# A change to a kernel

A Trainium2 kernel in raw Bass. Each change is traced through the code before it is run; then its result is given, and at the end why.

## The inputs

From the reference program:

~~~python
kernel_name = 'mk_cond_seq_d1_seqx_r2_8b4419'
_drawn_inputs = setup_inputs
def setup_inputs(seed: int=0):
    np.random.seed(seed)
    _w = jnp.asarray
    def _rec_inputs():
        import jax
        import jax.numpy as jnp
        _rk = jax.random.key(seed)
        x = -0.0003929 + 0.9999 * jax.random.normal(jax.random.fold_in(_rk, 1), (4, 1024, 512), jnp.float32)
        _lenS = 1024 - jax.random.randint(jax.random.fold_in(_rk, 7), (4,), 0, max(1, 1024 // 4) + 1, jnp.int32)
        _lenS2 = 1024 - jax.random.randint(jax.random.fold_in(_rk, 8), (4,), 0, max(1, 1024 // 4) + 1, jnp.int32)
        cond_256 = -0.0209273 + 1.04763 * jax.random.normal(jax.random.fold_in(_rk, 11), (4, 128), jnp.float32)
        return (x, cond_256)
    x, cond_256 = _rec_inputs()
    def _L0_cond_setup():
        import jax, jax.numpy as jnp
        import numpy as np
        EPS = 1e-06
        def act_quant(x):
            scale = 127.0 / jnp.clip(jnp.max(jnp.abs(x), axis=-1, keepdims=True), 1e-05, None)
            return jnp.clip(jnp.round(x * scale), -128.0, 127.0) / scale
        def weight_quant(w):
            scale = 1.0 / jnp.clip(jnp.mean(jnp.abs(w)), 1e-05, None)
            return jnp.clip(jnp.round(w * scale), -1.0, 1.0) / scale
        key = jax.random.key(seed)
        k0, k1, k2, k3, k4 = jax.random.split(key, 5)
        B, S, D, FF, C = (4, 2048, 512, 2048, 128)
        return {'x': jax.random.normal(k0, (B, S, D), jnp.float32), 'cond': jax.random.normal(k1, (B, C), jnp.float32), 'norm_w': jax.random.normal(k2, (D, C), jnp.float32) * 0.02, 'up_w': jax.random.normal(k3, (2 * FF, D), jnp.float32) * 0.02, 'down_w': jax.random.normal(k4, (D, FF), jnp.float32) * 0.02}
    _L0_cond_all = _L0_cond_setup()
    _L0_cond_in = {k: v for k, v in _L0_cond_all.items() if k in ('norm_w', 'up_w', 'down_w')}
    del _L0_cond_all
    return {'x': x, 'cond_256': cond_256, 'L0_cond_norm_w': _L0_cond_in['norm_w'], 'L0_cond_up_w': _L0_cond_in['up_w'], 'L0_cond_down_w': _L0_cond_in['down_w']}
def setup_inputs(seed=0):
    import zlib
    import numpy as np
    out = dict(_drawn_inputs(seed))
    spreads = {}
    factors = {}
    for name, (base, spread) in spreads.items():
        noise = np.random.default_rng([zlib.crc32(name.encode()), seed]).standard_normal(out[name].shape)
        drawn = base * np.exp(spread * noise) if base else spread * noise
        out[name] = jnp.asarray(drawn.astype(out[name].dtype))
    for name, factor in factors.items():
        out[name] = (out[name] * factor).astype(out[name].dtype)
    return out
~~~

## The kernel

This version passes the check below. Lines that stand in the diff are not repeated here, as marked.

~~~python
from contextlib import ExitStack
import concourse.bass as bass
from concourse import mybir
P = 128
ALU = mybir.AluOpType
ACT = mybir.ActivationFunctionType
F32 = mybir.dt.float32
I32 = mybir.dt.int32
FP16 = mybir.dt.float16
BF16 = mybir.dt.bfloat16
AX = mybir.AxisListType
RADD = bass.bass_isa.ReduceOp.add
RMAX = bass.bass_isa.ReduceOp.max
ROUND = 1.5 * 2.0 ** 23
EXPONENT = 0x7F800000
RSQRT_SEED = 0x5F3759DF
W_TOP = 2.0 ** 14
X_TOP = 2.0 ** 10
EPS = 1e-6
QMAX = 127.0
CLIP = 1e-5
def bass_cond_norm_geglu_bitlinear(
    nc: bass.Bass,
    x_rows: bass.AP,
    x_cols: bass.AP,
    cond_t: bass.AP,
    norm_t: bass.AP,
    up_t: bass.AP,
    down_t: bass.AP,
    out: bass.AP,
):
    T, D = x_rows.shape
    NB, _, cols = x_cols.shape
    C, B = cond_t.shape
    J = up_t.shape[0]
    KT = D // P
    TB = T // NB
    TT = TB // P
    WJ = 2 * KT * P
# ... lines 40 to 45 stand in the diff
    out = out.rearrange("(b p i) d -> b p (i d)", p=P, i=TT)
    ds = bass.ds
    with ExitStack() as ctx:
        def sb(name, shape, dt):
            return ctx.enter_context(nc.sbuf_tensor(name, shape, dt))
        def sem(name):
            return ctx.enter_context(nc.semaphore(name))
        w_hi = sb("w_hi", [P, J * WJ], FP16)
# ... lines 54 to 61 stand in the diff
        x_hi = sb("x_hi", [P, 2 * KT * TB], FP16)
        x_lo = sb("x_lo", [P, 2 * KT * TB], FP16)
        g = sb("g", [P, 2, TB], F32)
        h = sb("h", [P, J * TB], F32)
        h_max = sb("h_max", [P, TB], F32)
        scaled = sb("scaled", [P, 2, TB], F32)
# ... lines 68 to 74 stand in the diff
        cs = sb("cs", [P, KT * B], F32)
        cs_unscale = sb("cs_unscale", [P, 1], F32)
        peak = sb("peak", [P, 2], F32)
        peak_all = sb("peak_all", [P, 2], F32)
        p2 = sb("p2", [P, 2], F32)
        p2_inv = sb("p2_inv", [P, 2], F32)
        w_scale = sb("w_scale", [P, 2], F32)
        sumsq = sb("sumsq", [P, TT], F32)
        ms = sb("ms", [P, TT], F32)
        rs = sb("rs", [P, TT], F32)
        rs_t = sb("rs_t", [P, TT], F32)
        row_max = sb("row_max", [P, TT], F32)
        row_rec = sb("row_rec", [P, TT], F32)
        row_scale = sb("row_scale", [P, TT], F32)
        dequant = sb("dequant", [P, TT], F32)
        d_sums = sb("d_sums", [P, ND], F32)
        d_sum = sb("d_sum", [P, 1], F32)
        d_total = sb("d_total", [P, 1], F32)
        d_mean = sb("d_mean", [P, 1], F32)
        d_scale = sb("d_scale", [P, 1], F32)
        ident = sb("ident", [P, P], F32)
        ps_u = ctx.enter_context(nc.psum_tensor("ps_u", [P, 4, 512], F32))
        ps_y = ctx.enter_context(nc.psum_tensor("ps_y", [P, 2, 512], F32))
        ps_m = ctx.enter_context(nc.psum_tensor("ps_m", [P, 512], F32))
# ... lines 99 to 106 stand in the diff
        cs_matmul = sem("cs_matmul")
        cs_step = sem("cs_step")
        cs_peak = sem("cs_peak")
        cs_peak_all = sem("cs_peak_all")
        w_peak = sem("w_peak")
        w_peak_all = sem("w_peak_all")
        w_step = sem("w_step")
        w_scaled = sem("w_scaled")
        w_hi_ready = sem("w_hi_ready")
        w_ready = sem("w_ready")
        d_summed = sem("d_summed")
        d_sum_ready = sem("d_sum_ready")
        d_total_ready = sem("d_total_ready")
        d_step = sem("d_step")
        d_scale_ready = sem("d_scale_ready")
        d_pass = sem("d_pass")
        dw_ready = sem("dw_ready")
        sumsq_ready = sem("sumsq_ready")
        rs_step = sem("rs_step")
        rs_ready = sem("rs_ready")
        rs_rows = sem("rs_rows")
        xn_ready = sem("xn_ready")
        x_hi_ready = sem("x_hi_ready")
        x_lo_ready = sem("x_lo_ready")
        val_ready = sem("val_ready")
        gate_ready = sem("gate_ready")
        g_ready = sem("g_ready")
        h_abs_ready = sem("h_abs_ready")
        h_ready = sem("h_ready")
        h_max_ready = sem("h_max_ready")
        max_rows = sem("max_rows")
        row_step = sem("row_step")
        scale_ready = sem("scale_ready")
        dequant_ready = sem("dequant_ready")
        scale_rows = sem("scale_rows")
        scaled_ready = sem("scaled_ready")
# ... lines 143 to 160 stand in the diff
            def store_y(b):
                for i in range(TT):
                    sp.wait_ge(y_done, b * TT + i + 1)
# ... lines 164 to 192 stand in the diff
                store_y(b - 2)
            store_y(NB - 2)
            store_y(NB - 1)
# ... lines 196 to 218 stand in the diff
                    pe.wait_ge(h_ready, n - 1)
                up_half(b, j, s, 0)
            def turn_max(b):
                pe.wait_ge(h_max_ready, (b + 1) * J)
                if not isinstance(b, int) or b < NB - 1:
                    pe.wait_ge(xn_ready, (b + 2) * KT)
                else:
                    pe.wait_ge(xn_ready, NB * KT)
                for i in range(TT):
                    last = pe.transpose(ps_m[:, i * P:(i + 1) * P], h_max[:, i * P:(i + 1) * P], ident[:])
                last.then_inc(max_rows, 1)
            def spread_scale(b):
                pe.wait_ge(scale_ready, b + 1)
                for i in range(TT):
                    last = pe.transpose(ps_s[:, i * P:(i + 1) * P], row_scale[:, i:i + 1].to_broadcast([P, P]), ident[:])
                last.then_inc(scale_rows, 1)
            def spread_rs(b):
                pe.wait_ge(rs_ready, b + 1)
                if not isinstance(b, int) or b >= 2:
                    pe.wait_ge(scale_ready, b - 1)
                for i in range(TT):
                    last = pe.transpose(ps_m[:, i * P:(i + 1) * P], rs[:, i:i + 1].to_broadcast([P, P]), ident[:])
                last.then_inc(rs_rows, 1)
            def down(b, i):
                if i >= 2:
                    pe.wait_ge(y_done, b * TT + i - 1)
                for j in range(J):
                    last = pe.matmul(ps_y[:, i % 2, :], q[:, j * TB + i * P:j * TB + (i + 1) * P],
# ... lines 247 to 255 stand in the diff
                if not first:
                    spread_scale(b - 1)
                gate(b, 1, 1, first, first)
                val(b, 1, 1, first)
                with pe.Fori(1, 4) as i:
                    for s in range(2):
                        gate(b, 2 * i + s, s, prep=first)
                        val(b, 2 * i + s, s)
                if not last:
                    spread_rs(b + 1)
                if not first:
                    pe.wait_ge(q_ready, b * J)
                    pe.wait_ge(dw_ready, ND)
                for i in range(4):
                    gate(b, 8 + i, i % 2, prep=first)
                    val(b, 8 + i, i % 2)
                    if not first:
                        down(b - 1, i)
                with pe.Fori(6, 8) as i:
                    for s in range(2):
                        gate(b, 2 * i + s, s, prep=first)
                        val(b, 2 * i + s, s)
            pe.wait_ge(consts_loaded, 32)
            for kt in range(KT):
                last = pe.matmul(ps_y[:, 0, kt * B:(kt + 1) * B], norm_sb[:, kt * P:(kt + 1) * P], cond_sb[:],
                                 start=True, stop=True)
            last.then_inc(cs_matmul, 1)
            pe.wait_ge(ident_ready, 1)
            spread_rs(0)
            up_block(0, first=True)
            with pe.Fori(1, NB - 1) as b:
                up_block(b)
            up_block(NB - 1, last=True)
            turn_max(NB - 1)
            spread_scale(NB - 1)
            pe.wait_ge(h_ready, NB * J)
            for j in range(J):
                pe.wait_ge(q_ready, (NB - 1) * J + j + 1)
                for i in range(TT):
                    last = pe.matmul(ps_u[:, i, :], q[:, j * TB + i * P:j * TB + (i + 1) * P],
                                     dw[:, j * D:(j + 1) * D], start=(j == 0), stop=(j == J - 1))
                    if j == J - 1:
                        last.then_inc(y_ready, 1)
        @block.scalar
        def _(act):
            def gelu(b, j, s, first=False):
                n = b * J + j
                act.wait_ge(gate_ready, n + 1)
                if first:
                    act.wait_ge(w_scaled, 2)
                else:
                    act.wait_ge(h_max_ready, n - 1)
                act.activation(g[:, s, :], ps_u[:, 2 * s + 1, :], ACT.Gelu,
                               scale=w_unscale[:, ds(j, 1)]).then_inc(g_ready, 1)
            def absolute(b, j, s):
                act.wait_ge(h_ready, b * J + j + 1)
                act.activation(g[:, s, :], h[:, ds(j * TB, TB)], ACT.Abs).then_inc(h_abs_ready, 1)
            def squares(b):
                act.wait_ge(xr_loaded, (b + 1) * 16)
# ... lines 315 to 320 stand in the diff
                last.then_inc(sumsq_ready, 1)
            def high(b, kt):
                act.wait_ge(xn_ready, b * KT + kt + 1)
                if not isinstance(b, int) or b >= 2:
                    act.wait_ge(val_ready, (b - 1) * J)
# ... lines 326 to 373 stand in the diff
                        high(b + 1, k)
                with act.Fori(6, 8) as i:
                    for s in range(2):
                        pair(b, 2 * i + s, s)
            with act.Fori(1, NB - 1) as b:
                up_block(b)
            up_block(NB - 1, last=True)
        @block.gpsimd
        def _(pool):
            pool.memset(ident[:], 0.0).then_inc(ident_ready, 1)
            pool.wait_ge(ident_ready, 1)
            pool.affine_select(out=ident[:], in_=ident[:], compare_op=ALU.not_equal, fill=1.0, base=0,
                               pattern=[[-1, P]], channel_multiplier=1).then_inc(ident_ready, 1)
            pool.wait_ge(cs_peak, 1)
            pool.partition_all_reduce(peak_all[:, 0:1], peak[:, 0:1], P, RMAX).then_inc(cs_peak_all, 1)
            for j in range(J):
# ... lines 390 to 418 stand in the diff
                dve.tensor_scalar(a, a, 2.0 ** -100, 2.0 ** 110, ALU.max, ALU.min).then_inc(step, 1)
                dve.wait_ge(step, count + 1)
                dve.tensor_scalar(p.bitcast(I32), a.bitcast(I32), EXPONENT, None, ALU.bitwise_and).then_inc(step, 1)
                dve.wait_ge(step, count + 2)
                dve.reciprocal(pi, p).then_inc(step, 1)
                dve.wait_ge(step, count + 3)
            def weight_scale(j, slot):
                dve.wait_ge(w_peak_all, j + 1)
                power_of_two(slot, w_step, 4 * j)
                dve.tensor_scalar(w_unscale[:, ds(j, 1)], p2[:, slot:slot + 1], cs_unscale[:], None,
                                  ALU.mult).then_inc(w_step, 1)
                dve.wait_ge(w_step, 4 * j + 4)
                dve.tensor_scalar(w_scale[:, slot:slot + 1], p2_inv[:, slot:slot + 1], W_TOP, None,
                                  ALU.mult).then_inc(w_scaled, 1)
            def weight_low(j, slot):
# ... lines 434 to 440 stand in the diff
                dve.wait_ge(sumsq_ready, b + 1)
                if not isinstance(b, int) or b >= 1:
                    dve.wait_ge(rs_rows, b)
                dve.tensor_scalar(ms[:], sumsq[:], 1.0 / D, EPS, ALU.mult, ALU.add).then_inc(rs_step, 1)
                dve.wait_ge(rs_step, base + 1)
                dve.tensor_scalar(rs_t[:].bitcast(I32), ms[:].bitcast(I32), 1, None,
                                  ALU.logical_shift_right).then_inc(rs_step, 1)
                dve.wait_ge(rs_step, base + 2)
                dve.tensor_scalar(rs[:].bitcast(I32), rs_t[:].bitcast(I32), -1.0, float(RSQRT_SEED),
                                  ALU.mult, ALU.add).then_inc(rs_step, 1)
# ... lines 451 to 465 stand in the diff
                dve.wait_ge(rs_rows, b + 1)
                dve.wait_ge(xt_loaded, (b + 1) * 16)
                if kt >= 2:
                    dve.wait_ge(x_lo_ready, b * KT + kt - 1)
                elif not isinstance(b, int) or b >= 1:
                    dve.wait_ge(x_lo_ready, b * KT + kt - 1)
                dve.scalar_tensor_tensor(out=xn[:, kt % 2, :], in0=xt_raw[:, kt * TB:(kt + 1) * TB],
                                         scalar=cs[:, ds(kt * B + b // PER_B, 1)], in1=ps_m[:],
                                         op0=ALU.mult, op1=ALU.mult).then_inc(xn_ready, 1)
            def low(b, kt):
                at = ds((b % 2) * (KT * TB) + kt * TB, TB)
                dve.wait_ge(x_hi_ready, b * KT + kt + 1)
                dve.tensor_tensor(x_lo[:, at], xn[:, kt % 2, :], x_hi[:, at], ALU.subtract).then_inc(x_lo_ready, 1)
            def hidden(b, j, s, first=False):
                n = b * J + j
                at = ds(j * TB, TB)
                dve.wait_ge(val_ready, n + 1)
                dve.wait_ge(g_ready, n + 1)
                if not first:
                    dve.wait_ge(scaled_ready, n - J + 1)
                dve.scalar_tensor_tensor(out=h[:, at], in0=ps_u[:, 2 * s, :], scalar=w_unscale[:, ds(j, 1)],
                                         in1=g[:, s, :], op0=ALU.mult, op1=ALU.mult).then_inc(h_ready, 1)
            def peak_of(b, j, s, first=False):
                n = b * J + j
                dve.wait_ge(h_abs_ready, n + 1)
                if isinstance(j, int) and j == 0:
                    if not first:
                        dve.wait_ge(max_rows, b)
                    dve.tensor_copy(h_max[:], g[:, s, :]).then_inc(h_max_ready, 1)
                else:
                    dve.wait_ge(h_max_ready, n)
                    dve.tensor_tensor(h_max[:], g[:, s, :], h_max[:], ALU.max).then_inc(h_max_ready, 1)
            def row_scales(b):
                dve.wait_ge(max_rows, b + 1)
                dve.tensor_reduce(row_max[:], ps_m[:].rearrange("p (i n) -> p i n", i=TT), AX.X,
                                  ALU.max).then_inc(row_step, 1)
                dve.wait_ge(row_step, 3 * b + 1)
                dve.tensor_scalar(row_max[:], row_max[:], CLIP, None, ALU.max).then_inc(row_step, 1)
                dve.wait_ge(row_step, 3 * b + 2)
                dve.reciprocal(row_rec[:], row_max[:]).then_inc(row_step, 1)
                dve.wait_ge(row_step, 3 * b + 3)
                dve.tensor_scalar(row_scale[:], row_rec[:], QMAX, None, ALU.mult).then_inc(scale_ready, 1)
                dve.tensor_scalar(dequant[:], row_max[:], 1.0 / QMAX, d_mean[:], ALU.mult,
                                  ALU.mult).then_inc(dequant_ready, 1)
            def quantize(b, t):
                for s in range(2):
                    m = b * J + t + s
                    if isinstance(t, int) and t == 0:
                        dve.wait_ge(scale_rows, b + 1)
                    if not (isinstance(t, int) and t == 0):
                        dve.wait_ge(q_ready, m - 1)
                    dve.tensor_tensor(scaled[:, s, :], h[:, ds((t + s) * TB, TB)], ps_s[:],
                                      ALU.mult).then_inc(scaled_ready, 1)
                for s in range(2):
                    m = b * J + t + s
                    dve.wait_ge(scaled_ready, m + 1)
                    dve.tensor_scalar(q[:, ds((t + s) * TB, TB)], scaled[:, s, :], ROUND, ROUND, ALU.add,
                                      ALU.subtract).then_inc(q_ready, 1)
            def residual(b, i, bank):
                at = ds((b % XS) * (TT * D) + i * D, D)
                dve.wait_ge(y_ready, b * TT + i + 1)
                dve.wait_ge(dequant_ready, b + 1)
                dve.scalar_tensor_tensor(out=xr[:, at], in0=bank, scalar=dequant[:, i:i + 1], in1=xr[:, at],
                                         op0=ALU.mult, op1=ALU.add).then_inc(y_done, 1)
            dve.wait_ge(cs_matmul, 1)
            dve.tensor_scalar(cs_raw[:], ps_y[:, 0, 0:KT * B], 1.0, None, ALU.add).then_inc(cs_step, 1)
            dve.wait_ge(cs_step, 1)
            dve.tensor_reduce(peak[:, 0:1], cs_raw[:], AX.X, ALU.max, apply_absolute_value=True).then_inc(cs_peak, 1)
            dve.wait_ge(cs_peak_all, 1)
            power_of_two(0, cs_step, 1)
            dve.tensor_scalar(cs_unscale[:], p2[:, 0:1], 1.0 / (W_TOP * X_TOP), None, ALU.mult).then_inc(cs_step, 1)
            dve.tensor_scalar(cs[:], cs_raw[:], p2_inv[:, 0:1], X_TOP, ALU.mult, ALU.mult).then_inc(cs_step, 1)
            dve.wait_ge(cs_step, 6)
            weight_peak(0, 0)
# ... lines 540 to 583 stand in the diff
                hidden(b, 0, 0)
                quantize(b - 1, 2)
                peak_of(b, 0, 0)
                hidden(b, 1, 1)
                quantize(b - 1, 4)
                peak_of(b, 1, 1)
                with dve.Fori(1, 3) as i:
                    for s in range(2):
# ... lines 592 to 604 stand in the diff
                        norm(b + 1, k)
                        low(b + 1, k)
                    peak_of(b, 8 + k, k % 2)
                    residual(b - 1, k, ps_y[:, k % 2, :])
                with dve.Fori(6, 8) as i:
                    for s in range(2):
                        hidden(b, 2 * i + s, s)
                        peak_of(b, 2 * i + s, s)
            with dve.Fori(1, NB - 1) as b:
                up_block(b)
            up_block(NB - 1, last=True)
            row_scales(NB - 1)
            for t in range(0, J, 2):
                quantize(NB - 1, t)
            for i in range(TT):
                residual(NB - 1, i, ps_u[:, i, :])
def kernel(x, cond_256, L0_cond_norm_w, L0_cond_up_w, L0_cond_down_w):
    import numpy as _np
    import concourse.bacc as _bacc
    from concourse import mybir as _mybir
    from concourse.bass_utils import run_bass_kernel_spmd as _run
    x = _np.asarray(x)
    up, down = _np.asarray(L0_cond_up_w), _np.asarray(L0_cond_down_w)
    S0, S1, D = x.shape
    FF = down.shape[1]
    TB, KT, J = 512, D // 128, FF // 128
    rows = x.reshape(S0 * S1, D)
    laid = {
        "x_rows": rows,
        "x_cols": rows.reshape(-1, 128, TB // 128, KT, 128).transpose(0, 4, 3, 2, 1).reshape(-1, 128, KT * TB),
        "cond_t": _np.asarray(cond_256).T,
        "norm_t": _np.asarray(L0_cond_norm_w).T,
        "up_t": up.reshape(2, J, 128, KT, 128).transpose(1, 4, 0, 3, 2).reshape(J, 128, 2 * KT * 128),
        "down_t": down.reshape(D, J, 128).transpose(2, 1, 0).reshape(128, J * D),
    }
    nc = _bacc.Bacc("TRN2", target_bir_lowering=False, num_devices=1)
    arrays, args = {}, []
    for name, a in laid.items():
        a = _np.ascontiguousarray(a)
        arrays[f"in_{name}_dram"] = a
        args.append(nc.dram_tensor(f"in_{name}_dram", a.shape, _mybir.dt.from_np(a.dtype), kind="ExternalInput").ap())
    args.append(nc.dram_tensor("out_0_dram", rows.shape, _mybir.dt.float32, kind="ExternalOutput").ap())
    bass_cond_norm_geglu_bitlinear(nc, *args)
    r = _run(nc, [arrays], core_ids=[0])
    return r.results[0]["out_0_dram"].reshape(x.shape)
~~~

## The check

Each version is built for the chip and then run in the instruction-level simulator with its race detector on. The run must end, and the outputs must be finite and agree with the reference within bounds. A version can fail by a data race, a semaphore race, a deadlock, NaN or inf, wrong values, a read of memory that it has not written, or a refusal by the build. The simulator fills memory that was never written with NaN and refuses most reads of bytes that still belong to an earlier tile.

## Change 1, to the kernel above

~~~diff
--- before.py
+++ after.py
@@ -40,6 +40,7 @@
     PER_B = NB // B
     DC = WJ // D
     ND = J // DC
+    WS = 4
     XS = 3
     assert C == P and TB == 512 and D == 512 and cols == KT * TB and J == 16 and WJ == DC * D
     x_rows = x_rows.rearrange("(b p i) d -> b p (i d)", p=P, i=TT)
@@ -54,8 +55,7 @@
         w_lo = sb("w_lo", [P, J * WJ], FP16)
         w_unscale = sb("w_unscale", [P, J], F32)
         dw = sb("dw", [P, J * D], BF16)
-        up_raw = sb("up_raw", [P, 2, WJ], F32)
-        down_raw = sb("down_raw", [P, 2, WJ], F32)
+        w_raw = sb("w_raw", [P, WS, WJ], F32)
         xt_raw = sb("xt_raw", [P, KT * TB], F32)
         xr = sb("xr", [P, XS * TT * D], F32)
         xn = sb("xn", [P, 2, TB], F32)
@@ -68,7 +68,8 @@
         q = sb("q", [P, J * TB], BF16)
         sum_junk = q[:, 0:2 * WJ]
         square_junk = [q[:, 2 * WJ + k * TT * D:2 * WJ + (k + 1) * TT * D] for k in range(2)]
-        square_junk.append(up_raw[:, 0, :].bitcast(BF16))
+        square_junk.append(w_raw[:, 0, :].bitcast(BF16))
+        down_sum_raw = xr[:, 2 * TT * D:3 * TT * D].rearrange("p (s n) -> p s n", s=2)
         cond_sb = sb("cond_sb", [P, B], F32)
         norm_sb = scaled[:, 0, :]
         cs_raw = sb("cs_raw", [P, KT * B], F32)
@@ -99,8 +100,9 @@
         ps_s = ctx.enter_context(nc.psum_tensor("ps_s", [P, 512], F32))
         consts_loaded = sem("consts_loaded")
         ident_ready = sem("ident_ready")
-        up_loaded = [sem("up_loaded0"), sem("up_loaded1")]
-        down_loaded = [sem("down_loaded0"), sem("down_loaded1")]
+        up_loaded = [sem(f"up_loaded{k}") for k in range(WS)]
+        down_sum_loaded = [sem("down_sum_loaded0"), sem("down_sum_loaded1")]
+        down_loaded = [sem(f"down_loaded{k}") for k in range(WS)]
         xt_loaded = sem("xt_loaded")
         xr_loaded = sem("xr_loaded")
         y_stored = sem("y_stored")
@@ -143,18 +145,23 @@
         q_ready = sem("q_ready")
         y_ready = sem("y_ready")
         y_done = sem("y_done")
-        RS_STEPS = 14
+        SUM_AT = (0, 1, 2, 4, 6, 8, 10, 11)
+        RS_STEPS = 11
         block = ctx.enter_context(nc.Block())
         @block.sync
         def _(sp):
             def load_up(j, slot):
-                sp.dma_start(up_raw[:, slot, :], up_t[j]).then_inc(up_loaded[slot], 16)
-            def load_down(chunk, slot):
-                sp.dma_start(down_raw[:, slot, :], down_t[:, ds(chunk * WJ, WJ)]).then_inc(down_loaded[slot], 16)
+                sp.dma_start(w_raw[:, slot, :], up_t[j]).then_inc(up_loaded[slot], 16)
+            def load_down(chunk, to, loaded):
+                sp.dma_start(to, down_t[:, ds(chunk * WJ, WJ)]).then_inc(loaded, 16)
             def load_x(b):
                 if not isinstance(b, int) or b >= 1:
                     sp.wait_ge(xn_ready, b * KT)
                 sp.dma_start(xt_raw[:], x_cols[b]).then_inc(xt_loaded, 16)
+                load_x_rows(b)
+            def load_x_rows(b):
+                if isinstance(b, int) and b == XS - 1:
+                    sp.wait_ge(d_summed, ND)
                 if not isinstance(b, int) or b >= XS:
                     sp.wait_ge(y_stored, (b - XS + 1) * TT * 16)
                 sp.dma_start(xr[:, ds((b % XS) * (TT * D), TT * D)], x_rows[b]).then_inc(xr_loaded, 16)
@@ -164,29 +171,29 @@
                     sp.dma_start(out[b][:, i * D:(i + 1) * D], xr[:, ds((b % XS) * (TT * D) + i * D, D)]).then_inc(y_stored, 16)
             sp.dma_start(cond_sb[:], cond_t).then_inc(consts_loaded, 16)
             sp.dma_start(norm_sb, norm_t).then_inc(consts_loaded, 16)
+            load_x_rows(0)
             load_up(0, 0)
-            load_x(0)
-            load_up(1, 1)
+            sp.dma_start(xt_raw[:], x_cols[0]).then_inc(xt_loaded, 16)
+            for j in range(1, WS):
+                load_up(j, j)
+            for c in range(2):
+                load_down(c, down_sum_raw[:, c, :], down_sum_loaded[c])
             load_x(1)
-            load_down(0, 0)
-            load_down(1, 1)
-            def next_up(i, slot):
-                sp.wait_ge(w_ready, 2 * i + slot - 1)
-                load_up(2 * i + slot, slot)
-            def next_down(i, slot):
-                sp.wait_ge(d_summed, 2 * i + slot - 1)
-                load_down((2 * i + slot) % ND, slot)
-            with sp.Fori(1, ND // 2) as i:
-                for s in range(2):
-                    next_up(i, s)
-                    next_down(i, s)
-            with sp.Fori(ND // 2, J // 2) as i:
-                for s in range(2):
-                    next_up(i, s)
+            with sp.Fori(1, J // WS) as i:
+                for k in range(WS):
+                    sp.wait_ge(w_ready, WS * i + k - WS + 1)
+                    load_up(WS * i + k, k)
+                    if k % 2 == 1:
+                        c = k // 2
+                        sp.wait_ge(d_summed, 2 * i + c - 1)
+                        load_down(2 * i + c, down_sum_raw[:, c, :], down_sum_loaded[c])
             load_x(2)
-            with sp.Fori(ND // 2, ND) as i:
-                for s in range(2):
-                    next_down(i, s)
+            for c in range(ND):
+                if c < WS:
+                    sp.wait_ge(w_ready, J - WS + c + 1)
+                else:
+                    sp.wait_ge(dw_ready, c - WS + 1)
+                load_down(c, w_raw[:, c % WS, :], down_loaded[c % WS])
             store_y(0)
             with sp.Fori(XS, NB) as b:
                 load_x(b)
@@ -196,23 +203,26 @@
             sp.wait_ge(y_stored, NB * TT * 16)
         @block.tensor
         def _(pe):
-            def up_half(b, j, s, which):
+            def up_half(b, j, s, which, as_ready=False):
                 bank = ps_u[:, 2 * s + which, :]
                 done = (val_ready, gate_ready)[which]
                 for kt in range(KT):
+                    if as_ready:
+                        pe.wait_ge(x_hi_ready, b * KT + kt + 1)
+                        pe.wait_ge(x_lo_ready, b * KT + kt + 1)
                     w_at = ds(j * WJ + (which * KT + kt) * P, P)
                     x_at = ds((b % 2) * (KT * TB) + kt * TB, TB)
                     pe.matmul(bank, w_hi[:, w_at], x_hi[:, x_at], start=(kt == 0), stop=False)
                     pe.matmul(bank, w_hi[:, w_at], x_lo[:, x_at], start=False, stop=False)
                     last = pe.matmul(bank, w_lo[:, w_at], x_hi[:, x_at], start=False, stop=(kt == KT - 1))
                 last.then_inc(done, 1)
-            def gate(b, j, s, first=False, prep=False):
+            def gate(b, j, s, first=False, prep=False, as_ready=False):
                 n = b * J + j
                 if prep:
                     pe.wait_ge(w_ready, j + 1)
                 if not first:
                     pe.wait_ge(g_ready, n - 1)
-                up_half(b, j, s, 1)
+                up_half(b, j, s, 1, as_ready)
             def val(b, j, s, first=False):
                 n = b * J + j
                 if not first:
@@ -247,9 +257,7 @@
                                      dw[:, j * D:(j + 1) * D], start=(j == 0), stop=(j == J - 1))
                 last.then_inc(y_ready, 1)
             def up_block(b, first=False, last=False):
-                pe.wait_ge(x_lo_ready, (b + 1) * KT)
-                pe.wait_ge(x_hi_ready, (b + 1) * KT)
-                gate(b, 0, 0, first, first)
+                gate(b, 0, 0, first, first, as_ready=True)
                 if not first:
                     turn_max(b - 1)
                 val(b, 0, 0, first)
@@ -315,6 +323,8 @@
                 if not isinstance(b, int) or b >= 1:
                     act.wait_ge(rs_ready, b)
                 junk = square_junk[b if isinstance(b, int) and b <= 1 else 2]
+                if not isinstance(b, int) or b >= 2:
+                    act.wait_ge(dw_ready, ND - WS + 1)
                 for i in range(TT):
                     last = act.activation(junk[:, i * D:(i + 1) * D], xr[:, ds((b % XS) * (TT * D) + i * D, D)], ACT.Square,
                                           accum_out=sumsq[:, i:i + 1])
@@ -326,48 +336,42 @@
                 act.copy(x_hi[:, ds((b % 2) * (KT * TB) + kt * TB, TB)], xn[:, kt % 2, :]).then_inc(x_hi_ready, 1)
             def weight_high(j, slot):
                 act.wait_ge(w_scaled, j + 1)
-                act.activation(w_hi[:, ds(j * WJ, WJ)], up_raw[:, slot, :], ACT.Copy,
+                act.activation(w_hi[:, ds(j * WJ, WJ)], w_raw[:, j % WS, :], ACT.Copy,
                                scale=w_scale[:, slot:slot + 1]).then_inc(w_hi_ready, 1)
             def sum_down(chunk, slot):
-                act.wait_ge(down_loaded[slot], ((chunk - slot) // 2 + 1) * 16)
+                act.wait_ge(down_sum_loaded[slot], (chunk // 2 + 1) * 16)
                 if not isinstance(chunk, int) or chunk >= 2:
                     act.wait_ge(d_summed, chunk - 1)
-                act.activation(sum_junk[:, slot * WJ:(slot + 1) * WJ], down_raw[:, slot, :], ACT.Abs,
+                act.activation(sum_junk[:, slot * WJ:(slot + 1) * WJ], down_sum_raw[:, slot, :], ACT.Abs,
                                accum_out=d_sums[:, ds(chunk, 1)]).then_inc(d_summed, 1)
             squares(0)
             weight_high(0, 0)
             for kt in range(KT):
                 high(0, kt)
             weight_high(1, 1)
-            def first_pair(j, s, peeled=False):
-                gelu(0, j, s, first=peeled)
-                absolute(0, j, s)
-                weight_high(j + 2, s)
-            for s in range(2):
-                first_pair(s, s, peeled=True)
-                sum_down(s, s)
-            with act.Fori(1, 4) as i:
-                for s in range(2):
-                    first_pair(2 * i + s, s)
-                    sum_down(2 * i + s, s)
-            squares(1)
-            for k in range(4):
-                first_pair(8 + k, k % 2)
-                high(1, k)
-            for s in range(2):
-                first_pair(J - 4 + s, s)
-            for s in range(2):
-                gelu(0, J - 2 + s, s)
-                absolute(0, J - 2 + s, s)
+            for j in range(J):
+                if j + 2 < J:
+                    weight_high(j + 2, j % 2)
+                gelu(0, j, j % 2, first=j < 2)
+                absolute(0, j, j % 2)
+                if j in SUM_AT:
+                    sum_down(SUM_AT.index(j), SUM_AT.index(j) % 2)
+                if j == 5:
+                    squares(1)
+                if 8 <= j < 8 + KT:
+                    high(1, j - 8)
             def pair(b, j, s):
                 gelu(b, j, s)
                 absolute(b, j, s)
             def up_block(b, last=False):
-                with act.Fori(0, 4) as i:
+                with act.Fori(0, 2) as i:
                     for s in range(2):
                         pair(b, 2 * i + s, s)
                 if not last:
                     squares(b + 1)
+                with act.Fori(2, 4) as i:
+                    for s in range(2):
+                        pair(b, 2 * i + s, s)
                 for k in range(4):
                     pair(b, 8 + k, k % 2)
                     if not last:
@@ -390,29 +394,27 @@
                 s = j % 2
                 pool.wait_ge(w_peak, j + 1)
                 pool.partition_all_reduce(peak_all[:, s:s + 1], peak[:, s:s + 1], P, RMAX).then_inc(w_peak_all, 1)
-                if j == 9:
+                if j == J - 2:
                     pool.wait_ge(d_sum_ready, 1)
                     pool.partition_all_reduce(d_total[:], d_sum[:], P, RADD).then_inc(d_total_ready, 1)
             pool.wait_ge(d_scale_ready, 1)
             for i in range(ND // 2):
                 for s in range(2):
                     c = 2 * i + s
-                    raw = down_raw[:, s, :]
-                    pool.wait_ge(down_loaded[s], (ND // 2 + i + 1) * 16)
+                    raw = w_raw[:, c % WS, :]
+                    pool.wait_ge(down_loaded[c % WS], (c // WS + 1) * 16)
                     pool.tensor_scalar(raw, raw, d_scale[:], ROUND, ALU.mult, ALU.add).then_inc(d_pass, 1)
                     pool.wait_ge(d_pass, 2 * c + 1)
                     pool.tensor_scalar(raw, raw, -ROUND, 1.0, ALU.add, ALU.mult).then_inc(d_pass, 1)
                     pool.wait_ge(d_pass, 2 * c + 2)
                     pool.tensor_scalar(dw[:, ds(c * WJ, WJ)], raw, 1.0, -1.0, ALU.min, ALU.max).then_inc(dw_ready, 1)
-                    pool.wait_ge(dw_ready, c + 1)
-                    pool.sem_inc(d_summed, 1)
         @block.vector
         def _(dve):
             def weight_peak(j, slot):
-                dve.wait_ge(up_loaded[slot], ((j - slot) // 2 + 1) * 16)
+                dve.wait_ge(up_loaded[j % WS], (j // WS + 1) * 16)
                 if not isinstance(j, int) or j >= 2:
                     dve.wait_ge(w_peak_all, j - 1)
-                dve.tensor_reduce(peak[:, slot:slot + 1], up_raw[:, slot, :], AX.X, ALU.max,
+                dve.tensor_reduce(peak[:, slot:slot + 1], w_raw[:, j % WS, :], AX.X, ALU.max,
                                   apply_absolute_value=True).then_inc(w_peak, 1)
             def power_of_two(slot, step, count):
                 a, p, pi = peak_all[:, slot:slot + 1], p2[:, slot:slot + 1], p2_inv[:, slot:slot + 1]
@@ -434,7 +436,7 @@
                 dve.wait_ge(w_scaled, j + 1)
                 dve.wait_ge(w_hi_ready, j + 1)
                 at = ds(j * WJ, WJ)
-                dve.scalar_tensor_tensor(out=w_lo[:, at], in0=up_raw[:, slot, :], scalar=w_scale[:, slot:slot + 1],
+                dve.scalar_tensor_tensor(out=w_lo[:, at], in0=w_raw[:, j % WS, :], scalar=w_scale[:, slot:slot + 1],
                                          in1=w_hi[:, at], op0=ALU.mult, op1=ALU.subtract).then_inc(w_ready, 1)
             def rsqrt(b):
                 base = b * RS_STEPS
@@ -451,15 +453,15 @@
                 dve.wait_ge(rs_step, base + 3)
                 for k in range(3):
                     dve.tensor_tensor(rs_t[:], rs[:], rs[:], ALU.mult).then_inc(rs_step, 1)
-                    dve.wait_ge(rs_step, base + 4 * k + 4)
-                    dve.tensor_tensor(rs_t[:], rs_t[:], ms[:], ALU.mult).then_inc(rs_step, 1)
-                    dve.wait_ge(rs_step, base + 4 * k + 5)
-                    dve.tensor_scalar(rs_t[:], rs_t[:], -0.5, 1.5, ALU.mult, ALU.add).then_inc(rs_step, 1)
-                    dve.wait_ge(rs_step, base + 4 * k + 6)
-                    last = dve.tensor_tensor(rs[:], rs[:], rs_t[:], ALU.mult)
+                    dve.wait_ge(rs_step, base + 3 * k + 4)
+                    dve.scalar_tensor_tensor(out=rs_t[:], in0=rs_t[:], scalar=-0.5, in1=ms[:],
+                                             op0=ALU.mult, op1=ALU.mult).then_inc(rs_step, 1)
+                    dve.wait_ge(rs_step, base + 3 * k + 5)
+                    last = dve.scalar_tensor_tensor(out=rs[:], in0=rs_t[:], scalar=1.5, in1=rs[:],
+                                                    op0=ALU.add, op1=ALU.mult)
                     if k < 2:
                         last.then_inc(rs_step, 1)
-                        dve.wait_ge(rs_step, base + 4 * k + 7)
+                        dve.wait_ge(rs_step, base + 3 * k + 6)
                     else:
                         last.then_inc(rs_ready, 1)
             def norm(b, kt):
@@ -540,44 +542,43 @@
             rsqrt(0)
             weight_scale(0, 0)
             norm(0, 0)
-            norm(0, 1)
+            weight_peak(1, 1)
             weight_low(0, 0)
             low(0, 0)
+            norm(0, 1)
+            norm(0, 2)
             low(0, 1)
-            norm(0, 2)
+            low(0, 2)
             norm(0, 3)
-            low(0, 2)
+            weight_scale(1, 1)
             low(0, 3)
-            weight_peak(1, 1)
-            weight_scale(1, 1)
+            weight_peak(2, 0)
             weight_low(1, 1)
-            def hidden_first(j, s):
-                weight_peak(j + 2, s)
-                hidden(0, j, s, first=True)
-                weight_scale(j + 2, s)
-                weight_low(j + 2, s)
-                peak_of(0, j, s, first=True)
-            hidden_first(0, 0)
-            hidden_first(1, 1)
-            with dve.Fori(1, 4) as i:
-                for s in range(2):
-                    hidden_first(2 * i + s, s)
-            dve.wait_ge(d_summed, ND)
-            dve.tensor_reduce(d_sum[:], d_sums[:], AX.X, ALU.add).then_inc(d_sum_ready, 1)
-            rsqrt(1)
-            for k in range(4):
-                hidden_first(8 + k, k % 2)
-                norm(1, k)
-                low(1, k)
-            dve.wait_ge(d_total_ready, 1)
-            dve.tensor_scalar(d_mean[:], d_total[:], 1.0 / (J * P * D), CLIP, ALU.mult, ALU.max).then_inc(d_step, 1)
-            dve.wait_ge(d_step, 1)
-            dve.reciprocal(d_scale[:], d_mean[:]).then_inc(d_scale_ready, 1)
-            for s in range(2):
-                hidden_first(J - 4 + s, s)
-            for s in range(2):
-                hidden(0, J - 2 + s, s, first=True)
-                peak_of(0, J - 2 + s, s, first=True)
+            for j in range(J):
+                if j + 2 < J:
+                    weight_scale(j + 2, j % 2)
+                if j + 3 < J:
+                    weight_peak(j + 3, (j + 1) % 2)
+                if j + 2 < J:
+                    weight_low(j + 2, j % 2)
+                if j >= 1:
+                    peak_of(0, j - 1, (j - 1) % 2, first=True)
+                hidden(0, j, j % 2, first=True)
+                if j == 6:
+                    rsqrt(1)
+                if j == SUM_AT[-1]:
+                    dve.wait_ge(d_summed, ND)
+                    dve.tensor_reduce(d_sum[:], d_sums[:], AX.X, ALU.add).then_inc(d_sum_ready, 1)
+                if 8 <= j < 8 + KT:
+                    norm(1, j - 8)
+                    low(1, j - 8)
+                if j == J - 2:
+                    dve.wait_ge(d_total_ready, 1)
+                    dve.tensor_scalar(d_mean[:], d_total[:], 1.0 / (J * P * D), CLIP, ALU.mult,
+                                      ALU.max).then_inc(d_step, 1)
+                    dve.wait_ge(d_step, 1)
+                    dve.reciprocal(d_scale[:], d_mean[:]).then_inc(d_scale_ready, 1)
+            peak_of(0, J - 1, (J - 1) % 2, first=True)
             def up_block(b, last=False):
                 row_scales(b - 1)
                 quantize(b - 1, 0)
@@ -592,13 +593,13 @@
                         hidden(b, 2 * i + s, s)
                         quantize(b - 1, 4 * i + 2 * s + 2)
                         peak_of(b, 2 * i + s, s)
+                if not last:
+                    rsqrt(b + 1)
                 hidden(b, 6, 0)
                 quantize(b - 1, J - 2)
                 peak_of(b, 6, 0)
                 hidden(b, 7, 1)
                 peak_of(b, 7, 1)
-                if not last:
-                    rsqrt(b + 1)
                 for k in range(4):
                     hidden(b, 8 + k, k % 2)
                     if not last:
~~~

### Trace

1. Hunks in order. `WS = 4` is new. `w_raw` [P,4,1024] F32 replaces `up_raw` and `down_raw`, both [P,2,1024], so the space is unchanged at 16 KiB. `square_junk[2]` moves to `w_raw` slot 0, and `down_sum_raw` aliases `xr` slot 2. Loading semaphores become 4 `up_loaded`, 2 `down_sum_loaded` and 4 `down_loaded`. `SUM_AT` is added and `RS_STEPS` becomes 11. The SP order is rewritten. PE takes `x_hi`/`x_lo` per kt in the first gate. ACT `squares` gains a `dw_ready` wait and moves, and the first block is unrolled. Pool's `d_total` moves to j = 14 and its `sem_inc(d_summed)` goes. DVE's Newton step is fused, its prefix and first block are reordered, and `rsqrt(b+1)` moves earlier.

2. Sizes are NB=8, KT=4, J=16, WJ=1024, ND=8, TT=4, TB=512. `xr[:, 2*TT*D:3*TT*D]` is 2048 floats, which splits into 2 × 1024 as the rearrange asks. `w_raw[:, 0, :].bitcast(BF16)` is 2048 elements, exactly TT*D. Both aliases fit.

3. Can an up tile be overwritten too early? At i=1, k=0, `sp.wait_ge(w_ready, WS * i + k - WS + 1)` is 1, then tile 4 goes to slot 0. Count 1 means `weight_low(0)` is done; it waited `w_hi_ready` 1, so ACT's read is done, and the peak came earlier. Middle: i=2, k=1 loads tile 9 after 6, meaning tile 5 is finished. Last: tile 15 after 12, meaning tile 11. Each slot's semaphore has one DMA in flight, because that `w_ready` follows the peak's `up_loaded` wait. No early overwrite.

4. Down sums: chunk 2i+c waits `d_summed` 2i+c-1, so chunk 2i+c-2 has been read. `sum_down` waits `(chunk // 2 + 1) * 16` on its own slot: 16 for chunks 0 and 1, 64 for 6 and 7. Single flight again.

5. Does the `xr` alias collide with rows of block 2? `load_x(2)` reaches `sp.wait_ge(d_summed, ND)` before its row DMA. ACT alone increments `d_summed` now, exactly eight times, each on the reading activation. With Pool's increment removed, no remaining wait asks for more than 8. The alias is released in time.

6. Row and column loads share `xr_loaded` and `xt_loaded` across blocks. `load_x(1)` first waits `xn_ready` 4, which follows `rsqrt(0)`, `squares(0)` and the `xt_loaded` 16 wait. The first two loads are therefore never in flight together.

7. Second down pass: c=0..3 wait `w_ready` 13..16, freeing tiles 12..15 in slots 0..3. c=4..7 wait `dw_ready` 1..4, the third Pool op on the same slot. Pool waits `(c // WS + 1) * 16`, 16 then 32, so the counts match and each semaphore has one DMA in flight.

8. `square_junk[2]` in slot 0: chunk 4 is its last weight user, and `act.wait_ge(dw_ready, ND - WS + 1)` is 5, reached when chunk 4's final read completes. In the loop `b + 1` is not an int, so the wait and the third junk buffer are both chosen. `squares(0)` and `squares(1)` use `q`, which `quantize(0)` writes only after `sumsq_ready` and `d_summed` 8 have been seen by DVE.

9. DVE prefix: `norm(0,2)` needs `x_lo_ready` 1, and `low(0,0)` is issued before it. `norm(0,3)` needs 2, and `low(0,1)` precedes it. Each `low` waits `x_hi_ready`, so both readers of the `xn` slot are done. `weight_low(1,1)` needs `weight_high(1,1)`, which ACT issues after `high(0,3)`; `norm(0,3)` is already issued. Nothing circular.

10. DVE first block, j=0: `weight_scale(2)`, `weight_peak(3)`, `weight_low(2)`, `hidden(0,0)`. Could Pool overwrite `peak_all` slot 1 for tile 3 while tile 1's scale reads it? `weight_scale(1)` finished its `w_step` waits before `weight_peak(3)`. For `w_scale` slot 0, `weight_scale(2)` follows `weight_low(0)`, which waited for `weight_high(0)`. `peak` slot 1 is rewritten only after `w_peak_all` 2. The pattern repeats at j=7, with scale 9 and peak 10, and ends with peak 15 at j=12 and low 15 at j=13.

11. Cross-engine progress at a general j: ACT `weight_high(j+2)` needs DVE's scale, then DVE's low can run. `gelu(j)` needs `h_max_ready` j-1, from `peak_of(j-2)` in DVE trip j-1. `peak_of(j-1)` needs `absolute(j-1)`, whose `hidden(j-1)` is in the previous trip. PE gate j needs `w_ready` j+1, from trip j-2. Both `g` slots keep gelu, hidden, abs, peak in order.

12. Can SP's in-order waits starve a peak? Tile 6 is needed in trip 3; before it SP waits `d_summed` 1, from ACT j=0. Tile 10, trip 7: `d_summed` 3, ACT j=2. Tile 14, trip 11: `d_summed` 5, ACT j=6, and `w_ready` 11 from trip 8. Chunk 7, summed at ACT j=11, needs `w_ready` 12 from trip 9 and `d_summed` 6 from ACT j=8. No cycle.

13. Pool at j=14: `w_peak` 15 arrives in trip 11, as does `d_sum_ready`; `w_peak` 16 arrives in trip 12. DVE needs `w_peak_all` 16 in trip 13 and `d_total_ready` in trip 14. In trip 11 `d_summed` 8 comes from ACT after `absolute(11)`, which needs only the `hidden(11)` issued above it.

14. Newton counts: three setup steps, then increments 4,5,6; 7,8,9; 10,11, with the last op on `rs_ready`. That is 11, and the waits 3k+4, 3k+5, 3k+6 agree. `(rs²·-0.5)·ms`, then `(t+1.5)·rs`, is the same iteration. The aliased operands have identical access patterns.

15. The earlier `rsqrt(b+1)` waits `sumsq_ready` b+2, from `squares` after ACT j=3, and `rs_rows` b+1 before replacing `rs`. `spread_rs(b+1)` still waits `scale_ready` b before writing `ps_m`. For block 1, `squares(2)` needs rows 2 and `dw_ready` 5, which depend only on first-block work, Pool and SP. For block 2, rows 3 need `store_y(0)`, produced in block 1. Both are reachable.

16. PE waits `x_hi_ready` and `x_lo_ready` at b*KT+kt+1 before each kt of the first gate; after kt=3 all of the block is ready for `val`. The accumulation's bank receives no other writes meanwhile. `turn_max` keeps its own `xn_ready` wait.

17. No fault was found. The riskiest access is the square junk written over `w_raw` slot 0, closed by `act.wait_ge(dw_ready, ND - WS + 1)`; next is the `xr` alias, closed by `sp.wait_ge(d_summed, ND)`. The forecast is a pass, with a missed ordering in the rewritten first block as the remaining risk.

Verdict before the run: it passes the check (chance of passing: 88 in 100).

### Result

The version passed the check.

## Why change 1 passed

A near version deadlocked:

~~~text
DeadlockException: Deadlock detected!
simulate(): machine quiescent with 16 timeline(s) still parked — deadlock:
  Core 0: SP waits for DVE, DVE waits for ACT, ACT waits for SP.
  The program has branches, so an instruction said to be still to come may never run.
  Core 0: SP is stuck at I-4434 (FusedRegOps, just before kernel.py:153): w_ready (Sem124) is 7 and must be >= 8. DVE I-3217 (T
~~~

From that version to this one (the hunks that bear on the fault; 4 others are left out):

~~~diff
--- before.py
+++ after.py
@@ -146,4 +146,5 @@
         y_ready = sem("y_ready")
         y_done = sem("y_done")
+        SUM_AT = (0, 1, 2, 4, 6, 8, 10, 11)
         RS_STEPS = 11
         block = ctx.enter_context(nc.Block())
@@ -183,7 +184,8 @@
                     sp.wait_ge(w_ready, WS * i + k - WS + 1)
                     load_up(WS * i + k, k)
-                for c in range(2):
-                    sp.wait_ge(d_summed, 2 * i + c - 1)
-                    load_down(2 * i + c, down_sum_raw[:, c, :], down_sum_loaded[c])
+                    if k % 2 == 1:
+                        c = k // 2
+                        sp.wait_ge(d_summed, 2 * i + c - 1)
+                        load_down(2 * i + c, down_sum_raw[:, c, :], down_sum_loaded[c])
             load_x(2)
             for c in range(ND):
@@ -351,7 +355,7 @@
                 gelu(0, j, j % 2, first=j < 2)
                 absolute(0, j, j % 2)
-                if j < ND:
-                    sum_down(j, j % 2)
-                if j == 4:
+                if j in SUM_AT:
+                    sum_down(SUM_AT.index(j), SUM_AT.index(j) % 2)
+                if j == 5:
                     squares(1)
                 if 8 <= j < 8 + KT:
~~~

The easiest place to break was SP's in-order queue, where up tiles and sum chunks share one program order while ACT takes both in its own. In the near version the chunk loads stood after all four up loads of a trip, and ACT ran `sum_down(j, j % 2)`. At j = 4 ACT waits for chunk 4. SP loads chunk 4 only after tile 11, whose wait is 4·2+3-4+1 = 8. The eighth `w_ready` is `weight_low(7)`, which needs `weight_high(7)`, issued by ACT at j = 5, behind that wait. The message fits: `w_ready` is 7 and must be >= 8, with SP, DVE and ACT in a ring. The DVE line is cut off, so its instruction is likely `weight_low(7)`.

Now `if j in SUM_AT:` sums chunk 4 at j = 6. Its load follows tile 9, which waits for 6 (DVE trip 3). Chunk 6 follows tile 13, which waits for 10 (trip 7), and is summed at j = 10. By count, moving the loads alone would not do: chunk 6 at j = 6 would need `weight_high(9)` from j = 7 (not run). The rule, that a queue cannot pass its own wait, shows in the code and the message.

On a chip. No chip run of this version is shown, and a pass in the simulator leaves that open.

The trace in hindsight. The forecast was right. Step 12 decided it: it asked whether SP's in-order waits can starve the others, and its numbers recount correctly (`d_summed` 1, 3 and 5; `w_ready` 11 from trip 8; 12 from trip 9). It tested only chunk 7 against its place in `SUM_AT`, so "No cycle" covered chunk 4, where the near version stuck, without a count: `w_ready` 6 against a sum at j = 6. Step 17 named the `w_raw` slot 0 junk and the `xr` alias as riskiest and left out the load order. The pass settles, for the checker, the remaining first-block ordering doubt in step 17.

To carry over. When loads of two streams share one in-order queue and one engine consumes both in program order, compute for every load the trip that releases its wait and the trip that consumes it, the middle trips included.
